# A change to a kernel

A Trainium2 kernel in raw Bass for eight cores. Each change is traced through the code before it is run; then its result is given, and at the end why.

## The inputs

From the reference program:

~~~python
kernel_name = 'mk_seq_postln_d1_jaxref_1024_683f3a'
def setup_inputs(seed: int = 0):
    np.random.seed(seed)
    _w = jnp.asarray
    def _L0_attn_setup():
        import jax, jax.numpy as jnp
        import numpy as np
        DIM = 1024
        NUM_HEADS = 16
        NUM_KV_HEADS = 2
        HEAD_DIM = DIM // NUM_HEADS
        REPEATS = NUM_HEADS // NUM_KV_HEADS
        WINDOW = 256
        HALF = WINDOW // 2
        BATCH, SEQ = (2, 2048)
        key = jax.random.key(seed)
        ks = jax.random.split(key, 9)
        sc = 1.0 / np.sqrt(DIM)
        return {'x': jax.random.normal(ks[0], (BATCH, SEQ, DIM), jnp.float32), 'Wq': jax.random.normal(ks[1], (DIM, NUM_HEADS * HEAD_DIM), jnp.float32) * sc, 'bq': jax.random.normal(ks[2], (NUM_HEADS * HEAD_DIM,), jnp.float32) * 0.01, 'Wk': jax.random.normal(ks[3], (DIM, NUM_KV_HEADS * HEAD_DIM), jnp.float32) * sc, 'bk': jax.random.normal(ks[4], (NUM_KV_HEADS * HEAD_DIM,), jnp.float32) * 0.01, 'Wv': jax.random.normal(ks[5], (DIM, NUM_KV_HEADS * HEAD_DIM), jnp.float32) * sc, 'bv': jax.random.normal(ks[6], (NUM_KV_HEADS * HEAD_DIM,), jnp.float32) * 0.01, 'Wo': jax.random.normal(ks[7], (DIM, DIM), jnp.float32) * sc, 'bo': jax.random.normal(ks[8], (DIM,), jnp.float32) * 0.01}
    _L0_attn_in = _L0_attn_setup()
    def _L0_ffn_setup():
        import jax, jax.numpy as jnp
        import numpy as np
        DIM = 1024
        def _reference_tuple_inner(x, W_r, W_k, W_v, mu_r, mu_k):
            B, T, C = x.shape
            x_prev = jnp.concatenate([jnp.zeros((B, 1, C), x.dtype), x[:, :-1, :]], axis=1)
            xr = mu_r * x + (1.0 - mu_r) * x_prev
            xk = mu_k * x + (1.0 - mu_k) * x_prev
            r = jax.nn.sigmoid(jnp.einsum('btc,dc->btd', xr, W_r))
            k = jnp.einsum('btc,dc->btd', xk, W_k)
            k_act = jnp.square(jax.nn.relu(k))
            out = r * jnp.einsum('btc,dc->btd', k_act, W_v)
            new_state = x[:, -1, :]
            return (out, new_state)
        key = jax.random.key(seed)
        ks = jax.random.split(key, 6)
        B, T, C = (8, 2048, DIM)
        x = jax.random.normal(ks[0], (B, T, C), dtype=jnp.float32)
        s = 1.0 / np.sqrt(C)
        W_r = jax.random.uniform(ks[1], (C, C), jnp.float32, -s, s)
        W_k = jax.random.uniform(ks[2], (C, C), jnp.float32, -s, s)
        W_v = jax.random.uniform(ks[3], (C, C), jnp.float32, -s, s)
        mu_r = jax.random.uniform(ks[4], (C,), jnp.float32)
        mu_k = jax.random.uniform(ks[5], (C,), jnp.float32)
        return {'x': x, 'W_r': W_r, 'W_k': W_k, 'W_v': W_v, 'mu_r': mu_r, 'mu_k': mu_k}
    _L0_ffn_in = _L0_ffn_setup()
    _d = {
        "L0_attn_x": _L0_attn_in["x"],
        "L0_attn_Wq": _L0_attn_in["Wq"],
        "L0_attn_bq": _L0_attn_in["bq"],
        "L0_attn_Wk": _L0_attn_in["Wk"],
        "L0_attn_bk": _L0_attn_in["bk"],
        "L0_attn_Wv": _L0_attn_in["Wv"],
        "L0_attn_bv": _L0_attn_in["bv"],
        "L0_attn_Wo": _L0_attn_in["Wo"],
        "L0_attn_bo": _L0_attn_in["bo"],
        "L0_ffn_W_r": _L0_ffn_in["W_r"],
        "L0_ffn_W_k": _L0_ffn_in["W_k"],
        "L0_ffn_W_v": _L0_ffn_in["W_v"],
        "L0_ffn_mu_r": _L0_ffn_in["mu_r"],
        "L0_ffn_mu_k": _L0_ffn_in["mu_k"],
    }
    _x0 = _d["L0_attn_x"]
    _d["L0_attn_x"] = jax.random.normal(jax.random.fold_in(jax.random.key(seed), 1), (4, 4096, 1024), dtype=_x0.dtype)
    del _x0
    return _d
~~~

## The kernel

This version passes the check below. Lines that stand in the diff are not repeated here, as marked.

~~~python
import numpy as np
import concourse.bass as bass
import concourse.mybir as mybir
from concourse.bass_utils import run_bass_kernel_spmd
from contextlib import ExitStack
F32 = mybir.dt.float32
BF16 = mybir.dt.bfloat16
AF = mybir.ActivationFunctionType
ALU = mybir.AluOpType
D = 1024
KC = 8
B_ = 4
# ... lines 13 to 29 stand in the diff
        slot_units[n].append(len(units))
        units.append(u)
# ... lines 32 to 50 stand in the diff
            put(n, ("k", h, u[1]) if u[0] == "k" else (u[0], 2 * h + u[1], u[2]))
    return units, slot_units
UNITS, SLOT = plan_units()
INDEX = {u: k for k, u in enumerate(UNITS)}
BY_ACT = "KVqkr"
ACT_COUNT, DVE_COUNT = [], []
for _u in UNITS:
    ACT_COUNT.append((ACT_COUNT[-1] if ACT_COUNT else 0) + (_u[0] in BY_ACT))
    DVE_COUNT.append((DVE_COUNT[-1] if DVE_COUNT else 0) + (_u[0] not in BY_ACT))
def build_nc():
    nc = bass.Bass("TRN2", target_bir_lowering=False)
    st = ExitStack()
    def dram(name, shape, kind="ExternalInput"):
        return nc.dram_tensor(name, shape, F32, kind=kind)
    def sb(name, shape, dt=BF16):
        return st.enter_context(nc.sbuf_tensor(name, shape, dt))
    def sem(name):
        return st.enter_context(nc.semaphore(name))
    xt_in = [dram("xt%d" % g, [4, 128, 2, XW[g]]) for g in range(5)]
    xres = dram("xres", [NT * 128, D])
    wq_in = dram("wq", [4, 128, KC, 256])
    wk_in = dram("wk", [128, KC, 128])
    wv_in = dram("wv", [128, KC, 128])
    wo_in = dram("wo", [KC, 128, D])
    wr_in = dram("wr", [KC, 128, D])
    wkf_in = dram("wkf", [KC, 128, D])
# ... lines 77 to 83 stand in the diff
    bufq = sb("bufq", [128, KC, D])
    w16k = sb("w16k", [128, KC, 128])
    w16v = sb("w16v", [128, KC, 128])
    w16o = sb("w16o", [128, KC, D])
    w16r = sb("w16r", [128, KC, D])
    w16kf = sb("w16kf", [128, KC, D])
# ... lines 90 to 115 stand in the diff
    psc = st.enter_context(nc.psum_tensor("psc", [128, 4, 512], F32))
# ... lines 117 to 122 stand in the diff
    th = [bufq[:, 4 + 2 * h:6 + 2 * h, :].bitcast(F32).rearrange("p a b -> p (a b)") for h in range(2)]
    bq_s, bk_s, bv_s = cols[:, 0:8], cols[:, 8:9], cols[:, 9:10]
    m_lo, m_hi = cols[:, 10:11], cols[:, 11:12]
    mur_s, muk_s = cols[:, 12:20], cols[:, 20:28]
    d_cols, d_mask, d_ident, d_bo = sem("d_cols"), sem("d_mask"), sem("d_ident"), sem("d_bo")
    d_wk, d_wv, d_wo = sem("d_wk"), sem("d_wv"), sem("d_wo")
    d_wr, d_wkf, d_wvf = sem("d_wr"), sem("d_wkf"), sem("d_wvf")
    d_wq = [sem("d_wq%d" % j) for j in range(4)]
# ... lines 131 to 164 stand in the diff
            bank = u % 3
            if u >= 3:
                if UNITS[u - 3][0] in BY_ACT:
                    e.wait_ge(s_ea, ACT_COUNT[u - 3])
                else:
                    e.wait_ge(s_ed, DVE_COUNT[u - 3])
            if kind in "KV":
                w, w_sem = (w16k, d_wk) if kind == "K" else (w16v, d_wv)
                if kind == "K":
                    e.wait_ge(d_xt[a], 64)
                if a == 0:
                    e.wait_ge(w_sem, 16)
                for kc in range(KC):
                    mm = e.matmul(pm[:, bank, 0:XW[a]], w[:, kc, :], xt[:, a % 2, kc, 0:XW[a]],
                                  start=(kc == 0), stop=(kc == KC - 1))
            elif kind == "q":
                if a == 0 and b % 2 == 0:
                    e.wait_ge(d_wq[b // 2], 16)
                for kc in range(KC):
                    mm = e.matmul(pm[:, bank, 0:QHI[a] - QLO[a]],
                                  bufq[:, kc, 128 * b:128 * b + 128],
                                  xt[:, a % 2, kc, QLO[a]:QHI[a]],
# ... lines 187 to 201 stand in the diff
                    e.wait_ge(s_mix, 8 * a + 8)
                if a == 0 and b == 0:
                    e.wait_ge(d_wkf, 128)
                for j in range(2):
                    dc = 2 * b + j
                    for kc in range(KC):
                        mm = e.matmul(pm[:, bank, 256 * j:256 * j + 256],
                                      w16kf[:, kc, 128 * dc:128 * dc + 128],
                                      xk[a % 2][:, kc, :],
                                      start=(kc == 0), stop=(kc == KC - 1))
            elif kind == "r":
                if a == 0 and b == 0:
                    e.wait_ge(d_wr, 128)
                for kc in range(KC):
                    mm = e.matmul(pm[:, bank, :],
                                  xr[(a // 2) % 2][:, kc, 128 * (a % 2):128 * (a % 2) + 128],
                                  w16r[:, kc, 512 * b:512 * b + 512],
                                  start=(kc == 0), stop=(kc == KC - 1))
            else:
                if a % 2 == 0 and b == 0:
                    e.wait_ge(s_ka, 4 * (a // 2) + 4)
                if a == 0 and b == 0:
                    e.wait_ge(d_wvf, 128)
                for kc in range(KC):
                    mm = e.matmul(pm[:, bank, :],
                                  kact[(a // 2) % 2][:, kc, 128 * (a % 2):128 * (a % 2) + 128],
# ... lines 228 to 248 stand in the diff
        e.wait_ge(d_mask, 16)
# ... lines 250 to 278 stand in the diff
            if kind not in BY_ACT:
                return
            src = pm[:, u % 3, :]
            e.wait_ge(s_mm, u + 1)
# ... lines 283 to 354 stand in the diff
                             bias=st1[:, tau % 2, 9:10]).then_inc(s_y, 1)
            for t in range(2):
                h, f = divmod(n - F0 - 10 - 2 * t, 12)
                if f == 0 and 0 <= h < NH:
                    r = 2 * h + t
# ... lines 360 to 366 stand in the diff
                if f == 0 and 0 <= h < NH:
                    r = 2 * h + t
                    e.wait_ge(s_ln2, r + 1)
                    e.activation(zb[:, r % 2, :], zb[:, r % 2, :], AF.Identity,
# ... lines 371 to 398 stand in the diff
                return
            src = pm[:, u % 3, :]
            e.wait_ge(s_mm, u + 1)
            if kind == "o":
                z = zx[:, a % 2, 512 * b:512 * b + 512]
                if b == 0:
                    e.wait_ge(d_xres[a % 2], 16 * (a // 2 + 1))
                    if a >= 2:
                        e.wait_ge(s_ln1, a - 1)
                e.scalar_tensor_tensor(z, src, 1.0, z, ALU.mult, ALU.add,
                                       accum_out=st1[:, a % 2, b:b + 1]).then_inc(s_ed, 1)
            else:
                e.wait_ge(s_ea, ACT_COUNT[INDEX[("r", a, b)]])
                if a >= 2 and b == 0:
                    e.wait_ge(d_out[a % 2], 16 * (a // 2))
                e.scalar_tensor_tensor(zb[:, a % 2, 512 * b:512 * b + 512],
                                       th[a % 2][:, 512 * b:512 * b + 512], 1.0, src,
                                       ALU.add, ALU.mult).then_inc(s_ed, 1)
                if b == 1:
                    if a >= 2:
                        e.wait_ge(s_ln2, a - 1)
                    e.wait_ge(s_ed, DVE_COUNT[u])
                    e.scalar_tensor_tensor(zb[:, a % 2, :], zb[:, a % 2, :], 0.5,
                                           qy[:, a + 1, :, :].rearrange("p a b -> p (a b)"),
                                           ALU.mult, ALU.add,
                                           accum_out=st2[:, a % 2, 0:1]).then_inc(s_z2, 1)
        def shift_diff(h):
            par = h % 2
            e.wait_ge(d_yT[par], 16 * (2 * (h // 2) + 2 + par))
            if h == 0:
                e.wait_ge(d_yT[1], 16)
                e.wait_ge(s_mm, INDEX[("q", 4, 7)] + 1)
            e.tensor_copy(yT[:, par, :, 15:16], yT[:, 1 - par, :, 271:272]).then_inc(s_pc, 1)
            if h >= 2:
                e.wait_ge(s_mm, INDEX[("r", 2 * (h - 2) + 1, 1)] + 1)
            e.wait_ge(s_pc, h + 1)
            e.tensor_tensor(xr[par][:, :, :], yT[:, par, :, 16:272], yT[:, par, :, 15:271],
                            ALU.subtract).then_inc(s_d, 1)
        def mix(h, c):
            par = h % 2
            if c == 0:
                e.wait_ge(s_d, h + 1)
            e.scalar_tensor_tensor(xk[par][:, c, :], xr[par][:, c, :], muk_s[:, c:c + 1],
# ... lines 442 to 460 stand in the diff
            if 0 <= h < NH and c < 8:
                if c == 0:
                    shift_diff(h)
                mix(h, c)
    def gpsimd(e):
        def x_piece(g, j):
            e.dma_start(xt[:, g % 2, 2 * j:2 * j + 2, 0:XW[g]], xt_in[g].ap()[j]).then_inc(d_xt[g], 16)
        def wq_piece(j):
            e.dma_start(bufq[:, :, 256 * j:256 * j + 256], wq_in.ap()[j]).then_inc(d_wq[j], 16)
        e.dma_start(w16k[:, :, :], wk_in.ap()).then_inc(d_wk, 16)
        for j in range(4):
            x_piece(0, j)
        wq_piece(0)
        e.dma_start(mask[:, :, :], mask_in.ap()).then_inc(d_mask, 16)
        e.dma_start(ident[:, :], ident_in.ap()).then_inc(d_ident, 16)
        e.wait_ge(d_xt[0], 64)
        wq_piece(1)
        e.wait_ge(d_wq[0], 16)
        e.dma_start(w16v[:, :, :], wv_in.ap()).then_inc(d_wv, 16)
        wq_piece(2)
        e.wait_ge(d_wq[1], 16)
        wq_piece(3)
        e.wait_ge(d_wq[2], 16)
        e.dma_start(bo16[:, :], bo_in.ap()).then_inc(d_bo, 16)
        def small(ins, s=s_p):
            nonlocal n_p
            n_p += 1
            ins.then_inc(s, 1)
            e.wait_ge(s_p, n_p)
        n_p = 0
        def layer_norm(stat, two, masked, done):
            total = stat[:, 0:1]
            if two:
                small(e.tensor_tensor(stat[:, 3:4], stat[:, 0:1], stat[:, 1:2], ALU.add))
                total = stat[:, 3:4]
            small(e.tensor_scalar(stat[:, 4:5], total, -1.0 / D, 0.0, ALU.mult, ALU.add))
            small(e.tensor_tensor(stat[:, 5:6], stat[:, 4:5], stat[:, 4:5], ALU.mult))
            small(e.tensor_scalar(stat[:, 6:7], stat[:, 2:3], 1.0 / D, 1e-5, ALU.mult, ALU.add))
            small(e.tensor_tensor(stat[:, 7:8], stat[:, 6:7], stat[:, 5:6], ALU.subtract))
            if masked:
                small(e.tensor_tensor(stat[:, 10:11], stat[:, 7:8], mhalf[:, :], ALU.pow))
                small(e.tensor_tensor(stat[:, 8:9], stat[:, 10:11], m_lo, ALU.mult))
            else:
                small(e.tensor_tensor(stat[:, 8:9], stat[:, 7:8], mhalf[:, :], ALU.pow))
# ... lines 505 to 519 stand in the diff
            if n < 4:
                x_piece(1, n)
            if 4 <= n < 12:
                e.dma_start(w16o[:, n - 4, :], wo_in.ap()[n - 4]).then_inc(d_wo, 16)
            if 12 <= n < 14:
                e.dma_start(zx[:, n - 12, :], xres.ap()[128 * (n - 12):128 * (n - 12) + 128, :]) \
                    .then_inc(d_xres[n - 12], 16)
            if 0 <= piece < 4:
                if piece == 0:
                    e.wait_ge(s_mm, INDEX[("q", 0, 7)] + 1)
                x_piece(2, piece)
            if 4 <= piece < 8:
                if piece == 4:
                    e.wait_ge(s_mm, INDEX[("q", 1, 7)] + 1)
                x_piece(3, piece - 4)
            if 8 <= piece < 16:
                e.dma_start(w16kf[:, piece - 8, :], wkf_in.ap()[piece - 8]).then_inc(d_wkf, 16)
            if 16 <= piece < 20:
                if piece == 16:
                    e.wait_ge(s_mm, INDEX[("q", 2, 7)] + 1)
                x_piece(4, piece - 16)
            if 20 <= piece < 28:
                e.dma_start(w16r[:, piece - 20, :], wr_in.ap()[piece - 20]).then_inc(d_wr, 16)
            if 28 <= piece < 36:
                e.dma_start(w16vf[:, piece - 28, :], wvf_in.ap()[piece - 28]).then_inc(d_wvf, 16)
            for t in range(2):
                h, f = divmod(n - F0 - 11 - 2 * t, 12)
                if f == 0 and 0 <= h < NH:
                    r = 2 * h + t
                    e.wait_ge(s_sq2, r + 1)
                    layer_norm(st2[:, r % 2, :], False, False, s_ln2)
    def sync(e):
# ... lines 552 to 569 stand in the diff
                e.wait_ge(d_yT[par], 16 * before)
# ... lines 571 to 581 stand in the diff
            h, f = divmod(n - F0 + 12, 12)
            if 0 <= h < NH and f in (0, 2):
                par = h % 2
                if h == 0 and f == 0:
                    y_transpose(0, 1, 128, 0)
                if f == 0 and h >= 1:
                    e.wait_ge(s_pc, h)
                y_transpose(2 * h + 1 + f // 2, par, 64 * f, 2 * (h // 2) + par + f // 2)
            for t in range(2):
                h, f = divmod(n - F0 - 13 - 2 * t, 12)
                if f == 0 and 0 <= h < NH:
                    r = 2 * h + t
                    e.wait_ge(s_o, r + 1)
                    if r >= 2:
                        e.wait_ge(d_out[r % 2], 16 * (r // 2))
                    e.dma_start(out.ap()[128 * r:128 * r + 128, :], zb[:, r % 2, :]) \
                        .then_inc(d_out[r % 2], 16)
        e.wait_ge(d_out[0], 16 * NH)
        e.wait_ge(d_out[1], 16 * NH)
    with nc.Block() as block:
        @block.sync
        def _(e):
            sync(e)
        @block.gpsimd
        def _(e):
            gpsimd(e)
        @block.tensor
        def _(e):
            tensor(e)
        @block.scalar
        def _(e):
            scalar(e)
        @block.vector
        def _(e):
            vector(e)
    st.close()
    nc.finalize()
    return nc
_NC_CACHE = None
def _get_nc():
    global _NC_CACHE
    if _NC_CACHE is None:
        _NC_CACHE = build_nc()
    return _NC_CACHE
def _by_chunks(w):
    return np.ascontiguousarray(w.reshape(KC, 128, w.shape[1]))
def _rows_first(w):
    n = w.shape[1]
    return np.ascontiguousarray(w.reshape(KC, 128, n).transpose(1, 0, 2))
def _host_inputs(L0_attn_x, L0_attn_Wq, L0_attn_bq, L0_attn_Wk, L0_attn_bk,
                 L0_attn_Wv, L0_attn_bv, L0_attn_Wo, L0_attn_bo,
                 L0_ffn_W_r, L0_ffn_W_k, L0_ffn_W_v, L0_ffn_mu_r, L0_ffn_mu_k):
    x = np.ascontiguousarray(np.asarray(L0_attn_x, dtype=np.float32))
# ... lines 635 to 642 stand in the diff
        wk=_rows_first(np.asarray(L0_attn_Wk, np.float32)),
        wv=_rows_first(np.asarray(L0_attn_Wv, np.float32)),
        wo=_by_chunks(np.asarray(L0_attn_Wo, np.float32)[order, :]),
        wr=_by_chunks(np.asarray(L0_ffn_W_r, np.float32).T),
        wkf=_by_chunks(np.asarray(L0_ffn_W_k, np.float32).T),
# ... lines 648 to 661 stand in the diff
        xT = np.ascontiguousarray(xp.T).reshape(KC, 128, XC).transpose(1, 0, 2)
        cols = np.zeros((128, 32), dtype=np.float32)
        cols[:, 0:8] = bq
        cols[:, 8] = np.asarray(L0_attn_bk, np.float32)
        cols[:, 9] = np.asarray(L0_attn_bv, np.float32)
        cols[:, 10] = 0.0 if h == 0 else 1.0
        cols[:, 11] = 1.0 if h == 0 else 0.0
        cols[:, 12:20] = np.asarray(L0_ffn_mu_r, np.float32).reshape(8, 128).T
        cols[:, 20:28] = np.asarray(L0_ffn_mu_k, np.float32).reshape(8, 128).T
        m = dict(shared)
# ... lines 672 to 678 stand in the diff
def kernel(**inputs):
    in_maps = _host_inputs(**inputs)
    nc = _get_nc()
    res = run_bass_kernel_spmd(nc, in_maps, core_ids=list(range(8)))
    full = np.empty((B_, S, D), dtype=np.float32)
    for core in range(8):
        b, h = divmod(core, 2)
        full[b, h * T:(h + 1) * T, :] = np.asarray(res.results[core]["out"])
    return full
~~~

## The check

Each version is built for the chip and then run in the instruction-level simulator with its race detector on. The run must end, and the outputs must be finite and agree with the reference within bounds. A version can fail by a data race, a semaphore race, a deadlock, NaN or inf, wrong values, a read of memory that it has not written, or a refusal by the build. The simulator fills memory that was never written with NaN and refuses most reads of bytes that still belong to an earlier tile.

## Change 1, to the kernel above

~~~diff
--- before.py
+++ after.py
@@ -13,17 +13,18 @@
 S = 4096
 T = 2048
 NT = 17
+NB = 33
 NKEY = 19
-XC = NKEY * 128
-NP = 8 * NT
+XC = 192 + T + 128
+NP = 4 * NB
 NH = 8
 F0 = 72
 NSLOT = F0 + 12 * NH + 6
 BIG = 1.0e30
-XW = (512, 512, 512, 512, 384)
+XW = (512, 512, 512, 512, 320)
 QLO = (128, 0, 0, 0, 0)
-QHI = (512, 512, 512, 512, 256)
-GSLOT = (None, 6, 22, 36, 50)
+QHI = (512, 512, 512, 512, 192)
+GSLOT = (None, 7, 22, 36, 50)
 def plan_units():
     units, slot_units = [], {n: [] for n in range(-1, NSLOT)}
     def put(n, u):
@@ -32,19 +33,19 @@
     put(-1, ("K", 0, 0))
     put(-1, ("q", 0, 0))
     put(-1, ("q", 0, 1))
-    todo = {n: [("q", 0, n + 2)] for n in range(6)}
-    todo[1].append(("V", 0, 0))
+    todo = {n: [("q", 0, 2 * n + 2), ("q", 0, 2 * n + 3)] for n in range(3)}
+    todo[3] = [("V", 0, 0)]
     for g in range(1, 5):
-        free = [n for n in range(GSLOT[g], NSLOT) if n < 14 or n % 8 not in (6, 7)]
+        free = [n for n in range(GSLOT[g], NSLOT) if n < 11 or n % 8 not in (3, 4)]
         us = [("K", g, 0), ("V", g, 0)] + [("q", g, dc) for dc in range(8)]
         todo.update({n: [u] for n, u in zip(free, us)})
     ffn = [("k", j) for j in range(4)] + [(a, t, nh) for a in "rv" for t in range(2) for nh in range(2)]
     for n in range(NSLOT):
-        s, i = divmod(n, 8)
         for u in todo.get(n, ()):
             put(n, u)
-        if 1 <= s <= NT and i in (6, 7):
-            put(n, ("o", s - 1, i - 6))
+        tau, i = divmod(n - 11, 8)
+        if 0 <= tau < NT and i in (0, 1):
+            put(n, ("o", tau, i))
         if 0 <= n - F0 < 12 * NH:
             h, f = divmod(n - F0, 12)
             u = ffn[f]
@@ -77,7 +78,7 @@
     wvf_in = dram("wvf", [KC, 128, D])
     cols_in = dram("cols", [128, 32])
     bo_in = dram("bo", [1, D])
-    mask_in = dram("mask", [128, 2, 128])
+    mask_in = dram("mask", [128, 2, 64])
     ident_in = dram("ident", [128, 128])
     out = dram("out", [T, D], "ExternalOutput")
     bufx = sb("bufx", [128, 2, KC, 512])
@@ -90,26 +91,24 @@
     w16vf = sb("w16vf", [128, KC, D])
     qy = sb("qy", [128, NT, 8, 128])
     k16 = sb("k16", [128, XC])
-    vt = sb("vt", [128, 512])
-    v16 = sb("v16", [128, NKEY, 128])
-    p16 = sb("p16", [128, 16, 384])
-    pt = sb("pt", [128, 8, 2, 3, 128])
+    vt = sb("vt", [128, 64 + XC + 64])
+    v16 = sb("v16", [128, 2, NKEY, 128])
+    p16 = sb("p16", [128, 2, 2, 2, 2, 320])
+    pt = sb("pt", [128, 2, 2, 2, 5, 128])
     ao = sb("ao", [128, 2, 8, 128])
     zx = sb("zx", [128, 2, D], F32)
     yT = sb("yT", [128, 2, KC, 272])
-    krelu = sb("krelu", [128, 2, 512])
     zb = sb("zb", [128, 2, D], F32)
-    junk1 = sb("junk1", [128, D])
-    junk2 = sb("junk2", [128, D])
-    mask = sb("mask_s", [128, 2, 128])
+    junk = sb("junk", [128, D])
+    mask = sb("mask_s", [128, 2, 64])
     ident = sb("ident_s", [128, 128])
     bo16 = sb("bo16", [1, D])
-    ones1 = sb("ones1", [1, 128])
+    ones = sb("ones", [1, 128])
     cols = sb("cols_s", [128, 32], F32)
     bkm = sb("bkm", [128, 4], F32)
     nmax = sb("nmax", [128, 4, 2], F32)
-    sall = sb("sall", [128, 2, 16], F32)
-    rall = sb("rall", [128, 2, 16], F32)
+    sall = sb("sall", [128, 2, 8], F32)
+    rall = sb("rall", [128, 2, 8], F32)
     st1 = sb("st1", [128, 2, 12], F32)
     st2 = sb("st2", [128, 2, 12], F32)
     mhalf = sb("mhalf", [128, 1], F32)
@@ -117,6 +116,8 @@
     po = st.enter_context(nc.psum_tensor("po", [128, 512], F32))
     pm = st.enter_context(nc.psum_tensor("pm", [128, 3, 512], F32))
     xt = bufx
+    krelu = vt[:, 0:1024].rearrange("p (a b) -> p a b", b=512)
+    qb = qy[:, :, :, :].rearrange("p t a b -> p (t a b)").rearrange("p (s a b) -> p s a b", a=8, b=64)
     xr = [bufx[:, h, 0:4, :].rearrange("p a (b c) -> p (a b) c", c=256) for h in range(2)]
     xk = [bufx[:, h, 4:8, :].rearrange("p a (b c) -> p (a b) c", c=256) for h in range(2)]
     kact = [bufq[:, 2 * h:2 * h + 2, :].rearrange("p a (b c) -> p (a b) c", c=256) for h in range(2)]
@@ -131,34 +132,38 @@
     d_xt = [sem("d_xt%d" % g) for g in range(5)]
     d_xres = [sem("d_xres%d" % j) for j in range(2)]
     d_out = [sem("d_out%d" % j) for j in range(2)]
-    d_pt = [sem("d_pt%d" % j) for j in range(4)]
+    d_pt = [[sem("d_pt%d%d" % (r, j)) for j in range(2)] for r in range(2)]
     d_vt = sem("d_vt")
     d_yT = [sem("d_yT%d" % j) for j in range(2)]
     s_qk, s_mm, s_av = sem("s_qk"), sem("s_mm"), sem("s_av")
     s_cst, s_mx, s_rc, s_nm = sem("s_cst"), sem("s_mx"), sem("s_rc"), sem("s_nm")
     s_ed, s_z2, s_pc, s_d, s_mix = sem("s_ed"), sem("s_z2"), sem("s_pc"), sem("s_d"), sem("s_mix")
+    s_ka = sem("s_ka")
     s_ex, s_ea, s_ao, s_sq1 = sem("s_ex"), sem("s_ea"), sem("s_ao"), sem("s_sq1")
-    s_y, s_ka, s_sq2, s_o = sem("s_y"), sem("s_ka"), sem("s_sq2"), sem("s_o")
+    s_y, s_sq2, s_o = sem("s_y"), sem("s_sq2"), sem("s_o")
     s_p, s_ln1, s_ln2 = sem("s_p"), sem("s_ln1"), sem("s_ln2")
-    def key_group(tau):
-        return min((tau + 2) // 4, 4)
+    def key_group(b):
+        return min((64 * b + 319) // 512, 4)
+    def value_group(b):
+        return min((b // 2 + 2 + b % 2) // 4, 4)
     def tensor(e):
         def qk(n):
-            tau, i = divmod(n, 8)
-            if i == 0:
-                e.wait_ge(s_ea, ACT_COUNT[INDEX[("K", key_group(tau), 0)]])
-            if tau in (0, 3, 7, 11, 15):
-                e.wait_ge(s_ea, ACT_COUNT[INDEX[("q", (tau + 1) // 4, i)]])
+            b, j = divmod(n, 4)
+            if j == 0:
+                e.wait_ge(s_ea, ACT_COUNT[INDEX[("K", key_group(b), 0)]])
+            if b % 8 == 6 or b == 0:
+                e.wait_ge(s_ea, ACT_COUNT[INDEX[("q", (b + 2) // 8, 2 * j + 1)]])
             if n >= 2:
                 e.wait_ge(s_ex, n - 1)
             for g in range(2):
-                mm = e.matmul(psc[:, 2 * (n % 2) + g, 0:384],
-                              qy[64 * g:64 * g + 64, tau, i, :],
-                              k16[64 * g:64 * g + 64, 128 * tau:128 * tau + 384],
-                              start=True, stop=False)
+                e.matmul(psc[:, 2 * (n % 2) + g, 0:320],
+                         qb[64 * g:64 * g + 64, b + 1, 2 * j:2 * j + 2, :],
+                         k16[64 * g:64 * g + 64, 64 * b:64 * b + 320],
+                         start=True, stop=False)
             for g in range(2):
-                edges = psc[:, 2 * (n % 2) + g, 0:384].rearrange("p (c w) -> p c w", w=128)[:, 0:3:2, :]
-                mm = e.matmul(edges, ident[:, :], mask[:, :, :], start=False, stop=True)
+                edges = psc[:, 2 * (n % 2) + g, 0:320].rearrange("p (c w) -> p c w", w=64)[:, 0:5:4, :]
+                mm = e.matmul(edges, ident[64 * g:64 * g + 64, :], mask[64 * g:64 * g + 64, :, :],
+                              start=False, stop=True)
             mm.then_inc(s_qk, 1)
         def unit(u):
             kind, a, b = UNITS[u]
@@ -187,15 +192,16 @@
                                   start=(kc == 0), stop=(kc == KC - 1))
             elif kind == "o":
                 if b == 0:
-                    e.wait_ge(s_ao, 2 * a + 2)
+                    e.wait_ge(s_ao, 2 * a + 1)
+                if a == 0 and b == 0:
+                    e.wait_ge(s_cst, 1)
                 if a == 0 and b == 0:
                     e.wait_ge(d_wo, 128)
                     e.wait_ge(d_bo, 16)
-                    e.wait_ge(s_cst, 1)
                 for kc in range(KC):
                     e.matmul(pm[:, bank, :], ao[:, a % 2, kc, :], w16o[:, kc, 512 * b:512 * b + 512],
                              start=(kc == 0), stop=False)
-                mm = e.matmul(pm[:, bank, :], ones1[:, :], bo16[:, 512 * b:512 * b + 512],
+                mm = e.matmul(pm[:, bank, :], ones[:, :], bo16[:, 512 * b:512 * b + 512],
                               start=False, stop=True)
             elif kind == "k":
                 if b == 0:
@@ -228,21 +234,23 @@
                                   w16vf[:, kc, 512 * b:512 * b + 512],
                                   start=(kc == 0), stop=(kc == KC - 1))
             mm.then_inc(s_mm, 1)
-        def av(tau, half):
-            e.wait_ge(d_pt[2 * half], 16 * (tau + 1))
-            e.wait_ge(d_pt[2 * half + 1], 16 * (tau + 1))
-            if half == 0:
-                g_last = min((tau + 2) // 4, 4)
-                e.wait_ge(d_vt, 16 * (g_last + 1))
-            if 2 * tau + half >= 1:
-                e.wait_ge(s_ao, 2 * tau + half)
-            for c in range(3):
-                for g in range(2):
-                    mm = e.matmul(po[64 * g:64 * g + 64, :],
-                                  v16[:, tau + c, 64 * g:64 * g + 64],
-                                  pt[:, 4 * half:4 * half + 4, g, c, :],
-                                  start=(c == 0), stop=(c == 2),
-                                  tile_position=(0, 64 * g), skip_group_check=True)
+        def av(b):
+            r, k = b % 2, b // 2
+            e.wait_ge(d_pt[r][0], 16 * (k + 1))
+            e.wait_ge(d_pt[r][1], 16 * (k + 1))
+            e.wait_ge(d_vt, 32 * (value_group(b) + 1))
+            if b >= 1:
+                e.wait_ge(s_ao, b)
+            even = [(0, 128, 0, k + r), (0, 128, 1, k + r + 1), (0, 64, 2, k + r + 2)]
+            odd = [(64, 128, 2, k), (0, 128, 3, k + 1), (0, 128, 4, k + 2)]
+            for kind, parts in enumerate((even, odd)):
+                for m, (lo, hi, c, vc) in enumerate(parts):
+                    for g in range(2):
+                        mm = e.matmul(po[64 * g:64 * g + 64, 256 * kind:256 * kind + 256],
+                                      v16[lo:hi, (b + kind) % 2, vc, 64 * g:64 * g + 64],
+                                      pt[lo:hi, r, :, g, c, :],
+                                      start=(m == 0), stop=(m == 2),
+                                      tile_position=(lo, 64 * g), skip_group_check=True)
             mm.then_inc(s_av, 1)
         for u in SLOT[-1]:
             unit(u)
@@ -250,29 +258,29 @@
         e.wait_ge(d_ident, 16)
         qk(0)
         for n in range(NSLOT):
-            s, i = divmod(n, 8)
+            if n < 3:
+                for u in SLOT[n]:
+                    unit(u)
             if n + 1 < NP:
                 qk(n + 1)
-            for u in SLOT[n]:
-                unit(u)
-            if 1 <= s <= NT and i == 0:
-                av(s - 1, 0)
-            if 1 <= s <= NT and i == 4:
-                av(s - 1, 1)
+            if n >= 3:
+                for u in SLOT[n]:
+                    unit(u)
+            b, i = divmod(n - 8, 4)
+            if 0 <= b < NB and i == 0:
+                av(b)
     def scalar(e):
         e.add_instruction(mybir.InstLoadActFuncSet(
             name=nc.get_next_instruction_name(), act_func_set_id=0, ins=[], outs=[]))
-        def exp_pair(n):
-            tau, i = divmod(n, 8)
+        def exp_step(n):
+            b, j = divmod(n, 4)
             e.wait_ge(s_mx, n + 1)
-            if tau >= 1 and i % 2 == 0:
-                e.wait_ge(d_pt[i // 2], 16 * tau)
-            if tau >= 2 and i in (0, 4):
-                e.wait_ge(s_rc, 2 * (tau - 2) + i // 4 + 1)
+            if b >= 2 and j % 2 == 0:
+                e.wait_ge(d_pt[b % 2][j // 2], 16 * (b // 2))
             for g in range(2):
-                a = e.activation(p16[:, 2 * i + g, :], psc[:, 2 * (n % 2) + g, 0:384], AF.Exp,
+                a = e.activation(p16[:, b % 2, j // 2, g, j % 2, :], psc[:, 2 * (n % 2) + g, 0:320], AF.Exp,
                                  bias=nmax[:, n % 4, g:g + 1],
-                                 accum_out=sall[:, tau % 2, 2 * i + g:2 * i + g + 1])
+                                 accum_out=sall[:, b % 2, 2 * j + g:2 * j + g + 1])
             a.then_inc(s_ex, 1)
         def evac(u):
             kind, a, b = UNITS[u]
@@ -283,72 +291,77 @@
             if kind in "KV":
                 if a == 0 and kind == "K":
                     e.wait_ge(s_cst, 1)
-                if a >= 1 and kind == "V":
-                    e.wait_ge(d_vt, 16 * a)
-                dst = k16[:, 512 * a:512 * a + XW[a]] if kind == "K" else vt[:, 0:XW[a]]
+                if kind == "K":
+                    dst = k16[:, 512 * a:512 * a + XW[a]]
+                else:
+                    dst = vt[:, 64 + 512 * a:64 + 512 * a + XW[a]]
                 bias = bk_s if kind == "K" else bv_s
                 edge = bkm[:, 0:2] if kind == "K" else bkm[:, 2:4]
                 if a == 0:
-                    e.activation(dst[:, 0:256], src[:, 0:256], AF.Identity, bias=edge[:, 0:1])
-                    e.activation(dst[:, 256:512], src[:, 256:512], AF.Identity,
+                    e.activation(dst[:, 0:192], src[:, 0:192], AF.Identity, bias=edge[:, 0:1])
+                    e.activation(dst[:, 192:512], src[:, 192:512], AF.Identity,
                                  bias=bias).then_inc(s_ea, 1)
                 elif a == 4:
-                    e.activation(dst[:, 0:256], src[:, 0:256], AF.Identity, bias=bias)
-                    e.activation(dst[:, 256:384], src[:, 256:384], AF.Identity,
+                    e.activation(dst[:, 0:192], src[:, 0:192], AF.Identity, bias=bias)
+                    e.activation(dst[:, 192:320], src[:, 192:320], AF.Identity,
                                  bias=edge[:, 1:2]).then_inc(s_ea, 1)
                 else:
                     e.activation(dst, src, AF.Identity, bias=bias).then_inc(s_ea, 1)
             elif kind == "q":
                 w = QHI[a] - QLO[a]
-                t0 = (512 * a + QLO[a]) // 128 - 1
-                e.activation(qy[:, t0:t0 + w // 128, b, :],
-                             src[:, 0:w].rearrange("p (t c) -> p t c", c=128),
+                b0 = (512 * a + QLO[a] - 128) // 64
+                e.activation(qb[:, b0 + 1:b0 + 1 + w // 64, b, :],
+                             src[:, 0:w].rearrange("p (t c) -> p t c", c=64),
                              AF.Identity, bias=bq_s[:, b:b + 1]).then_inc(s_ea, 1)
             elif kind == "k":
-                e.activation(krelu[:, (4 * a + b) % 2, :], src, AF.Relu).then_inc(s_ea, 1)
+                if a == 0 and b == 0:
+                    e.wait_ge(d_vt, 32 * 5)
+                if 4 * a + b >= 2:
+                    e.wait_ge(s_ka, 4 * a + b - 1)
+                e.activation(krelu[:, b % 2, :], src, AF.Relu).then_inc(s_ea, 1)
             else:
                 if a >= 2 and b == 0:
                     e.wait_ge(s_ed, DVE_COUNT[INDEX[("v", a - 2, 1)]])
                 e.activation(th[a % 2][:, 512 * b:512 * b + 512], src, AF.Tanh,
                              scale=0.5).then_inc(s_ea, 1)
-        def square(h, j):
-            e.wait_ge(s_ea, ACT_COUNT[INDEX[("k", h, j)]])
-            if h >= 2 and j == 0:
-                e.wait_ge(s_mm, INDEX[("v", 2 * (h - 2) + 1, 1)] + 1)
-            e.activation(kact[h % 2][:, 2 * j:2 * j + 2, :],
-                         krelu[:, (4 * h + j) % 2, :].rearrange("p (a b) -> p a b", b=256),
-                         AF.Square).then_inc(s_ka, 1)
-        def ao_out(tau, half):
-            e.wait_ge(s_av, 2 * tau + half + 1)
+        def ao_out(b):
+            tau, half = divmod(b + 1, 2)
+            e.wait_ge(s_av, b + 1)
             if tau >= 2 and half == 0:
                 e.wait_ge(s_mm, INDEX[("o", tau - 2, 1)] + 1)
-            e.activation(ao[:, tau % 2, 4 * half:4 * half + 4, :],
-                         po[:, :].rearrange("p (a b) -> p a b", b=128),
-                         AF.Copy).then_inc(s_ao, 1)
+            heads = ao[:, tau % 2, :, 64 * half:64 * half + 64] \
+                .rearrange("p (s k a) q -> p k s a q", k=2, a=2)
+            for kind in range(2):
+                a = e.activation(heads[:, kind, :, :, :],
+                                 po[:, 256 * kind:256 * kind + 256].rearrange("p (s a q) -> p s a q", a=2, q=64),
+                                 AF.Copy)
+            a.then_inc(s_ao, 1)
+        def sq1_before(n):
+            return max(0, min(NT, (n - 15) // 8 + 1))
+        def sq2_before(n):
+            return sum(1 for h in range(NH) for t in range(2) if F0 + 10 + 2 * t + 12 * h < n)
         for u in SLOT[-1]:
             evac(u)
         for n in range(NSLOT):
-            s, i = divmod(n, 8)
-            if 1 <= s <= NT and i == 1:
-                ao_out(s - 1, 0)
-            if 1 <= s <= NT and i == 5:
-                ao_out(s - 1, 1)
-            for u in SLOT[n - 1]:
-                if UNITS[u][0] == "k":
-                    square(UNITS[u][1], UNITS[u][2])
+            b, i = divmod(n - 9, 4)
+            if 0 <= b < NB and i == 0:
+                ao_out(b)
             if n < NP:
-                exp_pair(n)
+                exp_step(n)
             for u in SLOT[n]:
                 evac(u)
-            if 2 <= s < NT + 2 and i == 0:
-                tau = s - 2
+            tau, i = divmod(n - 14, 8)
+            if 0 <= tau < NT and i == 0:
                 e.wait_ge(s_ed, DVE_COUNT[INDEX[("o", tau, 1)]])
                 if tau >= 1:
-                    e.wait_ge(s_ln1, tau)
-                e.activation(junk1[:, :], zx[:, tau % 2, :], AF.Square,
+                    e.wait_ge(s_sq1, tau)
+                if sq2_before(n) >= 1:
+                    e.wait_ge(s_sq2, sq2_before(n))
+                if tau >= 2:
+                    e.wait_ge(s_ln1, tau - 1)
+                e.activation(junk[:, :], zx[:, tau % 2, :], AF.Square,
                              accum_out=st1[:, tau % 2, 2:3]).then_inc(s_sq1, 1)
-            if 2 <= s < NT + 2 and i == 2:
-                tau = s - 2
+            if 0 <= tau < NT and i == 2:
                 e.wait_ge(s_ln1, tau + 1)
                 e.activation(qy[:, tau, :, :].rearrange("p a b -> p (a b)"), zx[:, tau % 2, :],
                              AF.Identity, scale=st1[:, tau % 2, 8:9],
@@ -360,7 +373,9 @@
                     e.wait_ge(s_z2, r + 1)
                     if r >= 1:
                         e.wait_ge(s_ln2, r)
-                    e.activation(junk2[:, :], zb[:, r % 2, :], AF.Square,
+                    if sq1_before(n + 1) >= 1:
+                        e.wait_ge(s_sq1, sq1_before(n + 1))
+                    e.activation(junk[:, :], zb[:, r % 2, :], AF.Square,
                                  accum_out=st2[:, r % 2, 2:3]).then_inc(s_sq2, 1)
             for t in range(2):
                 h, f = divmod(n - F0 - 12 - 2 * t, 12)
@@ -371,28 +386,40 @@
                                  scale=st2[:, r % 2, 8:9],
                                  bias=st2[:, r % 2, 9:10]).then_inc(s_o, 1)
     def vector(e):
-        e.memset(ones1[:, :], 1.0)
+        e.memset(ones[:, :], 1.0)
+        e.memset(vt[:, 0:64], 0.0)
+        e.memset(vt[:, 64 + XC:128 + XC], 0.0)
+        e.memset(ao[:, 0, :, 0:64], 0.0)
         e.memset(mhalf[:, :], -0.5)
         e.wait_ge(d_cols, 16)
         e.tensor_tensor(bkm[:, 0:1], bk_s, m_lo, ALU.mult)
         e.tensor_tensor(bkm[:, 1:2], bk_s, m_hi, ALU.mult)
         e.tensor_tensor(bkm[:, 2:3], bv_s, m_lo, ALU.mult)
         e.tensor_tensor(bkm[:, 3:4], bv_s, m_hi, ALU.mult).then_inc(s_cst, 1)
-        def max_pair(n):
+        def max_step(n):
             e.wait_ge(s_qk, n + 1)
-            e.tensor_reduce(nmax[:, n % 4, :], psc[:, 2 * (n % 2):2 * (n % 2) + 2, 0:384],
+            e.tensor_reduce(nmax[:, n % 4, :], psc[:, 2 * (n % 2):2 * (n % 2) + 2, 0:320],
                             mybir.AxisListType.X, ALU.max, negate=True).then_inc(s_mx, 1)
-        def recip(tau, half):
-            e.wait_ge(s_ex, 8 * tau + 4 * half + 4)
-            e.reciprocal(rall[:, tau % 2, 8 * half:8 * half + 8],
-                         sall[:, tau % 2, 8 * half:8 * half + 8]).then_inc(s_rc, 1)
-        def norm(tau, quarter):
-            if quarter % 2 == 0:
-                e.wait_ge(s_rc, 2 * tau + quarter // 2 + 1)
-            for hh in range(4 * quarter, 4 * quarter + 4):
-                t = e.tensor_scalar(p16[:, hh, :], p16[:, hh, :], rall[:, tau % 2, hh:hh + 1],
-                                    None, ALU.mult)
+        def normalise(b, pair):
+            e.wait_ge(s_ex, 4 * b + 2 * pair + 2)
+            e.reciprocal(rall[:, b % 2, 4 * pair:4 * pair + 4],
+                         sall[:, b % 2, 4 * pair:4 * pair + 4]).then_inc(s_rc, 1)
+            e.wait_ge(s_rc, 2 * b + pair + 1)
+            for j in range(2):
+                for g in range(2):
+                    part = p16[:, b % 2, pair, g, j, :]
+                    r = 4 * pair + 2 * j + g
+                    t = e.tensor_scalar(part, part, rall[:, b % 2, r:r + 1], None, ALU.mult)
             t.then_inc(s_nm, 1)
+        def square(u):
+            kind, a, b = UNITS[u]
+            if kind != "k":
+                return
+            e.wait_ge(s_ea, ACT_COUNT[u])
+            if a >= 2 and b == 0:
+                e.wait_ge(s_mm, INDEX[("v", 2 * (a - 2) + 1, 1)] + 1)
+            half = krelu[:, b % 2, :].rearrange("p (a b) -> p a b", b=256)
+            e.tensor_tensor(kact[a % 2][:, 2 * b:2 * b + 2, :], half, half, ALU.mult).then_inc(s_ka, 1)
         def evac(u):
             kind, a, b = UNITS[u]
             if kind in BY_ACT:
@@ -442,19 +469,15 @@
                                    yT[:, par, c, 15:271], ALU.mult, ALU.add)
             e.scalar_tensor_tensor(xr[par][:, c, :], xr[par][:, c, :], mur_s[:, c:c + 1],
                                    yT[:, par, c, 15:271], ALU.mult, ALU.add).then_inc(s_mix, 1)
-        max_pair(0)
+        max_step(0)
         for n in range(NSLOT):
-            s, i = divmod(n, 8)
-            if 1 <= s <= NT and i == 0:
-                recip(s - 1, 1)
-            if s < NT and i == 4:
-                recip(s, 0)
             if n + 1 < NP:
-                max_pair(n + 1)
-            if 1 <= s <= NT and i in (0, 1):
-                norm(s - 1, 2 + i)
-            if s < NT and i in (4, 5):
-                norm(s, i - 4)
+                max_step(n + 1)
+            b, i = divmod(n - 2, 4)
+            if 0 <= b < NB and i in (0, 2):
+                normalise(b, i // 2)
+            for u in SLOT[n - 1]:
+                square(u)
             for u in SLOT[n]:
                 evac(u)
             h, c = divmod(n - F0 + 8, 12)
@@ -505,15 +528,14 @@
             e.tensor_tensor(stat[:, 9:10], stat[:, 4:5], stat[:, 8:9], ALU.mult).then_inc(done, 1)
         e.wait_ge(s_cst, 1)
         for n in range(NSLOT):
-            s, i = divmod(n, 8)
-            if 0 <= s - 2 < NT and i == 1:
-                tau = s - 2
+            tau, i = divmod(n - 15, 8)
+            if 0 <= tau < NT and i == 0:
                 e.wait_ge(s_sq1, tau + 1)
                 layer_norm(st1[:, tau % 2, :], True, tau == 0, s_ln1)
-            if 2 <= s < NT and i == 3:
-                e.wait_ge(s_y, s - 1)
-                e.dma_start(zx[:, s % 2, :], xres.ap()[128 * s:128 * s + 128, :]) \
-                    .then_inc(d_xres[s % 2], 16)
+            if 0 <= tau < NT - 2 and i == 2:
+                e.wait_ge(s_y, tau + 1)
+                e.dma_start(zx[:, tau % 2, :], xres.ap()[128 * (tau + 2):128 * (tau + 3), :]) \
+                    .then_inc(d_xres[tau % 2], 16)
             piece = 2 * ((n - 14) // 3) + (n - 14) % 3 if n >= 14 and (n - 14) % 3 < 2 else -1
             if 1 <= n < 14 or 0 <= piece < 36:
                 e.wait_ge(s_ex, n)
@@ -552,18 +574,24 @@
         e.dma_start(cols[:, :], cols_in.ap()).then_inc(d_cols, 16)
         def v_transpose(g):
             e.wait_ge(s_ea, ACT_COUNT[INDEX[("V", g, 0)]])
-            if g >= 1:
-                e.wait_ge(d_vt, 16 * g)
-            e.dma_start(v16[:, 4 * g:4 * g + XW[g] // 128, :], vt[:, 0:XW[g]],
-                        transpose=True).then_inc(d_vt, 16)
-        def p_transpose(tau, quarter):
-            e.wait_ge(s_nm, 4 * tau + quarter + 1)
-            if tau >= 1:
-                e.wait_ge(s_av, 2 * (tau - 1) + quarter // 2 + 1)
-                e.wait_ge(d_pt[quarter], 16 * tau)
-            e.dma_start(pt[:, 2 * quarter:2 * quarter + 2, :, :, :].rearrange("p a g c q -> p (a g c) q"),
-                        p16[:, 4 * quarter:4 * quarter + 4, :].rearrange("p a (c b) -> p (a c) b", b=128),
-                        transpose=True).then_inc(d_pt[quarter], 16)
+            if g == 0:
+                e.wait_ge(s_cst, 1)
+            else:
+                e.wait_ge(d_vt, 32 * g)
+            chunks = -(-XW[g] // 128)
+            for copy in range(2):
+                e.dma_start(v16[:, copy, 4 * g:4 * g + chunks, :],
+                            vt[:, 512 * g + 64 - 64 * copy:512 * g + 64 - 64 * copy + 128 * chunks],
+                            transpose=True).then_inc(d_vt, 16)
+        def p_transpose(b, pair):
+            r = b % 2
+            e.wait_ge(s_nm, 2 * b + pair + 1)
+            if b >= 2:
+                e.wait_ge(s_av, b - 1)
+                e.wait_ge(d_pt[r][pair], 16 * (b // 2))
+            e.dma_start(pt[:, r, pair, :, :, :].rearrange("p g c q -> p (g c) q"),
+                        p16[:, r, pair, :, :, :].rearrange("p g s w -> p (g s w)"),
+                        transpose=True).then_inc(d_pt[r][pair], 16)
         def y_transpose(tau, par, col, before):
             e.wait_ge(s_y, tau + 1)
             if before >= 1:
@@ -571,11 +599,9 @@
             e.dma_start(yT[:, par, :, 16 + col:144 + col], qy[:, tau, :, :],
                         transpose=True).then_inc(d_yT[par], 16)
         for n in range(NSLOT):
-            s, i = divmod(n, 8)
-            if 1 <= s <= NT and i in (0, 1):
-                p_transpose(s - 1, 2 + i)
-            if s < NT and i in (4, 5):
-                p_transpose(s, i - 4)
+            b, j = divmod(n - 2, 4)
+            if 0 <= b < NB and j in (0, 2):
+                p_transpose(b, j // 2)
             for u in SLOT[n - 1]:
                 if UNITS[u][0] == "V" and n >= 1:
                     v_transpose(UNITS[u][1])
@@ -635,8 +661,8 @@
     heads = np.array([h for i in range(8) for h in (i, 8 + i)])
     order = (heads[:, None] * 64 + np.arange(64)[None, :]).reshape(-1)
     wq = _rows_first(np.asarray(L0_attn_Wq, np.float32)[:, order])
-    r = np.arange(128)[:, None]
-    w = np.arange(128)[None, :]
+    r = np.arange(128)[:, None] % 64
+    w = np.arange(64)[None, :]
     mask = np.stack([np.where(w >= r, 0.0, -BIG), np.where(w < r, 0.0, -BIG)], 1).astype(np.float32)
     shared = dict(
         wq=np.ascontiguousarray(wq.reshape(128, KC, 4, 256).transpose(2, 0, 1, 3)),
@@ -648,14 +674,14 @@
         wvf=_by_chunks(np.asarray(L0_ffn_W_v, np.float32).T),
         bo=np.ascontiguousarray(np.asarray(L0_attn_bo, np.float32).reshape(1, D)),
         mask=mask,
-        ident=np.eye(128, dtype=np.float32),
+        ident=np.tile(np.eye(64, dtype=np.float32), (2, 2)),
     )
     bq = np.asarray(L0_attn_bq, np.float32)[order].reshape(8, 128).T
     in_maps = []
     for core in range(8):
         b, h = divmod(core, 2)
         t0 = h * T
-        lo = t0 - 256
+        lo = t0 - 192
         xp = np.zeros((XC, D), dtype=np.float32)
         s_lo, s_hi = max(lo, 0), min(lo + XC, S)
         xp[s_lo - lo:s_hi - lo, :] = x[b, s_lo:s_hi, :]
@@ -672,7 +698,7 @@
         for g in range(5):
             xg = xT[:, :, 512 * g:512 * g + XW[g]].reshape(128, 4, 2, XW[g])
             m["xt%d" % g] = np.ascontiguousarray(xg.transpose(1, 0, 2, 3))
-        m["xres"] = np.ascontiguousarray(xp[128:128 + NT * 128, :])
+        m["xres"] = np.ascontiguousarray(xp[64:64 + NT * 128, :])
         m["cols"] = cols
         in_maps.append(m)
     return in_maps
~~~

### Trace

1. Hunks in order.
 - Constants: `NB = 33`, `XC = 192 + T + 128`, `NP = 4 * NB`, `XW[4] = 320`, `QHI[4] = 192`, `GSLOT[1] = 7`.
 - `plan_units`: two q units per slot at first, V0 in slot 3, o units at `n - 11`.
 - Buffers: `vt` and `v16` grow; `p16` and `pt` are reshaped; `krelu` aliases `vt`; `qb` aliases `qy`; one `junk`; `mask` and `ident` fold to 64.
 - `tensor`: `qk` for 64-query blocks, `av(b)` into bank `po` as two groups.
 - `scalar`: `exp_step`, evacuations, `ao_out`, shared `junk`.
 - `vector`: new memsets, `normalise`, `square` moved from ACT.
 - `gpsimd`: new norm slots. `sync`: two V transposes, new P transposes. Host: offsets, mask, ident.

2. Do the host offsets agree? `lo = t0 - 192`, so xp 192 is t0. Query block b starts at xp 128+64b. Residual tile tau starts at 64+128tau, so its halves are b=2tau-1 and b=2tau, and tile 1 starts at t0. The missing half, tile 0 half 0, comes from `e.memset(ao[:, 0, :, 0:64], 0.0)`. Only the last row of tile 0 feeds the shift, and that is block 0. Widths 4*512+320=2368 equal XC.

3. Score shapes: the stationary operand is 2*64=128 columns, the moving one 320, and the output fits one bank. The first edge keeps key >= p-128, the last keeps key < p+128. `np.tile(np.eye(64...), (2, 2))` with K=64 sends mask row m%64 to row m. Each g has its own row half and its own bank, for scores and mask alike, so row halves never share a `psc` bank.

4. Q aliases: `b0` is 0, 6, 14, 22, 30 and the counts 6, 8, 8, 8, 3 fill `qb` slots 1..33 of 34. LN1 tile tau overwrites slots 2tau and 2tau+1, whose last user is qk(8tau+3). ACT writes it in slot 16+8tau, after passing a later `s_mx` wait (and for the last tile, every `s_mx`). That WAR is ordered.

5. Early slots. PE issues q(0,2), q(0,3) before qk(1), which waits for q(0,3); ACT evacuates both in slot 0 after exp(0). Slots 1 and 2 repeat this. Bank waits u-3 refer back to evacuated units. No cycle appears. Group 1 takes slots 7,8,9,10,13..18; block 6 is needed at PE slot 23. Group 4 ends at slot 63, and `shift_diff(0)` at slot 64 waits for q(4,7).

6. V0 now follows q(0,7), yet `x_piece(2, ...)` waits for q(0,7). Can it overwrite xt[0] under V0? At n=14 gpsimd also runs `e.wait_ge(s_ex, n)`; exp(13) needs qk(13), issued after V0, and matmuls complete in order. This closes the question.

7. V copies: copy 0 holds keys 128vc on, copy 1 holds 128vc-64 on. Group 4 reads `vt` to 2112+384=2496, exactly its width; the last 64 columns are zeroed. Waits of 32 per group, with the next group issued only after that total, leave no ambiguous count. `krelu` starts after `d_vt` reaches 160.

8. P transpose: 2*2*320=1280 columns make 10 chunks, five per g. Chunk 2 holds the end of s=0 in partitions 0..63 and the start of s=1 in 64..127. For b=0, even uses V chunks 0,1,2 of copy 0; odd uses copy 1, chunk 0 rows 64..127, then 1,2. For b=31 (k=15), even uses copy 1 chunks 16,17,18 and odd copy 0 chunks 15,16,17. For b=32, both end at 18 of 19. Values agree. Output column (kind, pair, a, q) maps to head chunk 4pair+2kind+a, as `ao_out` has it.

9. Reuse: exp(b) waits for 16*(b//2) transposes of its parity; transpose b waits `s_av >= b-1`, meaning av(b-2) finished. The final normalise, b=32 pair 1, needs `s_ex` 132, the exact total. `square` of k unit m is followed by the m+2 evacuation waiting `s_ka >= m+1`; the former is one DVE slot earlier, so it progresses.

10. Norms: o(tau) waits `s_ao >= 2tau+1`, supplied in ACT slot 9+8tau, before slot 11+8tau. Square, LN1 and y stand at 14, 15, 16+8tau. The residual reload waits `s_y`. The two `junk` counts name only squares earlier in ACT order, so they add no cycle.

11. Space: bufx, bufq and six weights take 102400 bytes; qy 34816, k16 4736, vt 4992, v16 9728, p16+pt 20480, ao 4096, zx+zb 16384, yT 8704, junk 2048, mask+ident+bo16+ones 2816, the small ones about 500. That is about 211700 against about 212800. It fits.

12. The `av` tile positions, by hand. For every b the `po` writes end kind 0 with c=2, `(lo, hi) = (0, 64)`, at `(0, 0)` and `(0, 64)`. Kind 1 then opens with `(64, 128, 2, k)` at `(64, 0)` and `(64, 64)`. All have K=64, 64 output partitions and 256 columns, in the single bank `po`. Does anything separate (0,0) from (64,0)? The only instruction between is (0,64), and the only waits in `av` stand before its loop.

13. Is queue order enough? The Trainium skill on PSUM says different row tiles may not access one bank at the same time, that software must synchronise them, and that two such TensorE writes of one tiling mode in one bank and quadrant raise a collision from four fp32 columns on. Its TensorE page has matmuls on different row groups start about 4 ns apart, so they overlap. Disjoint columns 0:256 and 256:512 do not help: the rule counts bank and quadrant. Rows 0..63 and rows 64..127 both drive partitions 0..63 of `po`.

14. Accumulation bits: kind 1's start clears the bank's bits after kind 0's last matmul in issue order, so there would be no numeric loss without the overlap. The old `av` used K=128 throughout and had no such pair.

15. Weighing: index maths, counts and slot order all closed. The unclosed place is the row-tile pair in `po`, first met at av(0) in slot 8 and repeated for every block. The forecast is a PSUM bank conflict between unsynchronised matmuls; the remaining doubt is whether the race detector treats same-queue row tiles as concurrent.

Verdict before the run: it fails with a data race (chance of passing: 42 in 100).

### Result

The version failed with a data race.

~~~text
PsumBankConflict: PSUM bank conflict (core 0): PE WRITE(po) and the earlier PE WRITE(po) both use PSUM bank 4, partitions 0-31, and nothing orders them: the earlier instruction is PE instruction #141 and engine PE is only synchronized with PE instructions through #112. PSUM collision: two Tensor Engine matmuls from different row tiles (stationary operands at SBUF partitions 0 and 64, tiling mode 64x64) write the same PSUM bank quadrant (partitions 0-63 and 0-63) without ordering. The PE array runs different row tiles of one tiling mode concurrently; on trn2 this is NRT error 1004 (PSUM_COLLISION) at 4 or more fp32 columns per matmul and silently wrong sums at 1-2 columns.
Prior Instruction I-1190 :  PE Matmult out=[dt.float32@po_set:[[512, 64], [1, 256]]] in=[dt.bfloat16@pt_set+256:[[5120, 64], [1280, 2], [1, 128]], dt.bfloat16@v16_set+256:[[4864, 64], [1, 64]]] start_tensor_calc=False stop_tensor_calc=True tile_size=(64, 64) tile_position=(0, 0) 
Current Instruction I-1192 :  PE Matmult out=[dt.float32@po_set+256:[[512, 64], [1, 256]]] in=[dt.bfloat16@pt_set+327936:[[5120, 64], [1280, 2], [1, 128]], dt.bfloat16@v16_set+313728:[[4864, 64], [1, 64]]] start_tensor_calc=True stop_tensor_calc=False tile_size=(64, 64) tile_position=(64, 0) 
~~~

## Trying a fix

Steps 12 and 13 found it. I-1190 is kind 0 with `c=2` at `(0, 0)`; I-1192 opens kind 1 at `(64, 0)`, and both write `po`. A repair can supply completion of kind 0 before kind 1; `psc`, `po` and `pm` already fill all eight banks.

~~~diff
--- before.py
+++ after.py
@@ -139,5 +139,5 @@
     s_cst, s_mx, s_rc, s_nm = sem("s_cst"), sem("s_mx"), sem("s_rc"), sem("s_nm")
     s_ed, s_z2, s_pc, s_d, s_mix = sem("s_ed"), sem("s_z2"), sem("s_pc"), sem("s_d"), sem("s_mix")
-    s_ka = sem("s_ka")
+    s_ka, s_even = sem("s_ka"), sem("s_even")
     s_ex, s_ea, s_ao, s_sq1 = sem("s_ex"), sem("s_ea"), sem("s_ao"), sem("s_sq1")
     s_y, s_sq2, s_o = sem("s_y"), sem("s_sq2"), sem("s_o")
@@ -245,4 +245,7 @@
             odd = [(64, 128, 2, k), (0, 128, 3, k + 1), (0, 128, 4, k + 2)]
             for kind, parts in enumerate((even, odd)):
+                if kind == 1:
+                    mm.then_inc(s_even, 1)
+                    e.wait_ge(s_even, b + 1)
                 for m, (lo, hi, c, vc) in enumerate(parts):
                     for g in range(2):
~~~

The last kind 0 matmul raises `s_even` to `b + 1`, and matmuls complete in order, so both row-0 tiles have finished before a row-64 tile starts. The next block is held by `s_ao`. The count rises once per block and depends on issued work only, so no cycle arises. The other neighbours in `po` differ in tiling mode, K=128 against K=64. The remaining doubt is whether the detector accepts those pairs, or a later fault that the stop at the first block hid. Chance of passing: 76 in 100.

The patched version passed the check.

The run confirms that `s_even` orders kind 0 before kind 1 in every block; the patched version was not run on a chip. It cures the fault and keeps the change's layout. It gives up the overlap between the two row halves. "The other neighbours in `po` differ in tiling mode" is false: `c=0` and `c=1`, like `c=3` and `c=4`, are both K=128 on the same rows.

## Why change 1 failed

The rule that decides the case is in the Trainium skill's PSUM page and in the message: two row tiles of one tiling mode may not write one bank quadrant unsynchronised, even at disjoint columns. The old `av` used all 128 rows throughout, so it had no second row tile.

The fault would also show on a chip: at 256 columns the page gives error 1004, measured on trn2. This kernel was not run on a chip.

The trace in hindsight. Steps 12 and 13 decided it, and both hold. Step 9 words one count loosely: the wait value 16*(b//2) stands for b//2 transposes at 16 each. Recounted and correct: slots 7 to 10 and 13 to 18 for group 1, slot 63 for the end of group 4, 2496 columns of `vt`, `s_ex` 132, chunks 16 to 18 for the even half of b=31, and about 211700 bytes. The result settles the doubt left in step 15: the detector does treat row tiles on one queue as concurrent. The patched version keeps the layout, aliases and counts that the other steps closed.

To carry over. When a change splits the contraction of a matmul into row tiles, such as rows 0-63 and 64-127, list every pair of matmuls from different row tiles of one tiling mode that write one PSUM bank quadrant, next to each other in the queue or not. Require a completion wait or an explicit drain between the two, disjoint columns or not.
